# A change to a kernel

A Trainium2 kernel in Tile for eight cores. Each change is traced through the code before it is run; then its result is given, and at the end why.

## The inputs

From the reference program:

~~~python
kernel_name = 'mk_seq_postln_d1_jaxref_r8_7a7bdb'
~~~

The reference program's inputs, by name, type and shape, before any split over the cores:

~~~text
L0_attn_x: bfloat16 [4, 1024, 128]
L0_attn_time_decay: bfloat16 [128]
L0_attn_time_first: bfloat16 [128]
L0_attn_time_mix_k: bfloat16 [1, 1, 128]
L0_attn_time_mix_v: bfloat16 [1, 1, 128]
L0_attn_time_mix_r: bfloat16 [1, 1, 128]
L0_attn_W_key: bfloat16 [128, 128]
L0_attn_W_value: bfloat16 [128, 128]
L0_attn_W_receptance: bfloat16 [128, 128]
L0_attn_W_output: bfloat16 [128, 128]
L0_ffn_centroids: bfloat16 [8, 128]
L0_ffn_routing_bias: bfloat16 [8]
L0_ffn_Wfc_r: bfloat16 [8, 512, 128]
L0_ffn_Wproj_r: bfloat16 [8, 128, 512]
L0_ffn_Wfc_sh: bfloat16 [2, 512, 128]
L0_ffn_Wproj_sh: bfloat16 [2, 128, 512]
~~~

## The kernel

This version passes the check below.

~~~python
import numpy as np
import concourse.bass as bass
import concourse.tile as tile
from concourse import mybir
BF = mybir.dt.bfloat16
F32 = mybir.dt.float32
I32 = mybir.dt.int32
U32 = mybir.dt.uint32
ALU = mybir.AluOpType
ACT = mybir.ActivationFunctionType
ENG = mybir.EngineType
ALL8 = ("core_a", "core_b", "hbm")
GROUPS = [list(range(8))]
T = 512
NG = 4
C = 128
NC = T // C
RCLAMP = 40.0
ORDER = [
    1, 0, 5, 10, 2, 3, 17, 4, 12, 9, 14, 6, 13, 15, 19, 7, 8, 11, 16, 18, 29, 25, 42, 46, 21, 30, 37, 23, 38,
    22, 33, 39, 40, 20, 24, 43, 51, 26, 27, 28, 47, 52, 77, 58, 31, 32, 54, 45, 59, 35, 78, 41, 44, 34, 55, 53,
    56, 48, 67, 57, 65, 60, 36, 71, 79, 80, 81, 69, 72, 73, 66, 95, 112, 61, 64, 114, 68, 85, 74, 75, 62, 99,
    63, 70, 76, 86, 82, 87, 88, 49, 89, 90, 83, 84, 118, 143, 103, 94, 91, 115, 141, 146, 142, 92, 50, 93, 252,
    253, 255, 144, 145, 147, 148, 149, 180, 185, 219, 258, 256, 261, 150, 181, 119, 259, 151, 262, 120, 152,
    153, 154, 264, 116, 182, 121, 183, 221, 122, 267, 270, 265, 268, 271, 254, 273, 257, 279, 274, 155, 186,
    117, 222, 187, 220, 156, 157, 276, 277, 123, 280, 224, 260, 263, 266, 269, 184, 158, 188, 159, 282, 283,
    124, 225, 226, 285, 223, 272, 275, 189, 190, 161, 125, 227, 288, 286, 289, 278, 281, 291, 284, 131, 294,
    292, 295, 126, 297, 287, 191, 192, 300, 165, 298, 301, 290, 127, 193, 128, 194, 303, 228, 229, 230, 293,
    306, 195, 196, 304, 307, 309, 310, 160, 197, 231, 296, 299, 200, 312, 198, 162, 315, 232, 199, 201, 233,
    313, 236, 237, 302, 305, 129, 163, 316, 318, 319, 308, 321, 132, 133, 164, 324, 311, 314, 322, 325, 327,
    130, 166, 167, 168, 317, 320, 234, 170, 169, 238, 330, 333, 134, 135, 136, 239, 137, 240, 171, 328, 202,
    203, 138, 139, 323, 336, 326, 235, 329, 205, 140, 204, 331, 334, 332, 339, 337, 340, 342, 335, 338, 345,
    172, 173, 241, 174, 348, 343, 346, 341, 344, 351, 347, 243, 206, 207, 349, 208, 175, 176, 177, 178, 179,
    354, 352, 355, 357, 350, 360, 353, 242, 209, 210, 244, 211, 245, 212, 246, 213, 214, 215, 216, 217, 218,
    363, 356, 358, 361, 364, 366, 367, 359, 369, 362, 370, 365, 247, 248, 372, 249, 250, 368, 371, 251, 373,
    374, 375, 376, 377, 378, 379, 380, 105,
]
ENGINES = (
    "-------------------ddd-a-a----a------apda---ppda--a-a-pp---adp-a-a-d--p--pa--p--d--d----------------"
    "p-p--d---p-p--p-d----d------------p-------------ddppp-a----------------pp---------------------------"
    "-----p--------d-----------------------d------dp-------p-dp----p---d-----p----p---a--------------dd--"
    "-------dpp-p---p----------d-d-d-----p------------------------------"
)
def input_shard_spec():
    return {
        "L0_attn_x": (("core_a", "core_b"), None, None),
        "L0_ffn_Wfc_r": (ALL8, None, None),
        "L0_ffn_Wproj_r": (ALL8, None, None),
        "L0_ffn_Wfc_sh": (None, ALL8, None),
        "L0_ffn_Wproj_sh": (None, None, ALL8),
    }
def kernel(tc, ins, outs):
    nc = tc.nc
    V, S, P_, G = nc.vector, nc.scalar, nc.tensor, nc.gpsimd
    out = outs[0]
    x = ins["L0_attn_x"]
    def vec(n):
        t = ins["L0_attn_" + n]
        v = t[0, 0, :] if len(t.shape) == 3 else t[:]
        return v.rearrange("(p o) -> p o", o=1)
    with (
        tc.sbuf_pool(name="const", bufs=1) as cp,
        tc.sbuf_pool(name="work", bufs=1) as wp,
        tc.sbuf_pool(name="hbuf", bufs=12) as hb_pool,
        tc.psum_pool(name="pup", bufs=3) as pu,
        tc.psum_pool(name="pone", bufs=5) as po,
        tc.manual_schedule(engines={ENG.PE, ENG.DVE, ENG.Activation, ENG.Pool, ENG.SP}),
    ):
        def const(shape, dt, name):
            return cp.tile(shape, dt, name=name)
        def one(shape, dt, name):
            return po.tile(shape, dt, name=name, tag="one")
        def upt(shape, dt, name):
            return pu.tile(shape, dt, name=name, tag="up")
        x0 = const([128, NG, 128], BF, "x0")
        x1h = const([128, NG, 128], BF, "x1h")
        wraw = const([128, 4, 128], BF, "wraw")
        vecs = {n: const([128, 1], BF, n) for n in ("time_decay", "time_first", "time_mix_k", "time_mix_v", "time_mix_r")}
        pidt = const([128, 1], U32, "pidt")
        fraw = const([128, 5, 128], BF, "fraw")
        praw = const([128, 5, 128], BF, "praw")
        craw = const([8, 128], BF, "craw")
        biasb = const([128, 8], BF, "biasb")
        ident = const([128, 128], BF, "ident")
        identf = const([128, 128], F32, "identf")
        center = const([128, 128], BF, "center")
        ramp = const([128, T], F32, "ramp")
        epsb = const([128, 1], F32, "epsb")
        floor = const([128, 1], F32, "floor")
        ln2 = const([128, 1], F32, "ln2")
        mhalf = const([128, 1], F32, "mhalf")
        def load_vec(eng, n):
            eng.dma_start(out=vecs[n][:], in_=vec(n))
        def load_w(i, n):
            nc.sync.dma_start(out=wraw[:, i, :], in_=ins["L0_attn_W_" + n][:, :])
        S.dma_start(out=x0[:], in_=x[0, 0:T, :].rearrange("(p g) c -> p g c", g=NG))
        load_vec(S, "time_decay")
        S.preload_act_table_set("natural_log_exp_and_others")
        nc.sync.dma_start(out=pidt[:], in_=nc.partition_id_tensor[:, :].partition_broadcast(128))
        nc.sync.dma_start(out=x1h[:], in_=x[0, T : 2 * T, :].rearrange("(p g) c -> p g c", g=NG))
        load_vec(nc.sync, "time_mix_k")
        load_w(1, "value")
        load_vec(nc.sync, "time_mix_v")
        nc.sync.dma_start(out=praw[:, 0:4, :], in_=ins["L0_ffn_Wproj_r"][0].rearrange("d (k f) -> d k f", k=4))
        load_w(2, "receptance")
        load_vec(nc.sync, "time_first")
        load_vec(nc.sync, "time_mix_r")
        load_w(3, "output")
        G.dma_start(out=wraw[:, 0, :], in_=ins["L0_attn_W_key"][:, :])
        def eye(t):
            G.memset(t[:], 0.0)
            G.affine_select(
                out=t[:], in_=t[:], compare_op=ALU.not_equal, fill=1.0, base=0, pattern=[[-1, 128]], channel_multiplier=1
            )
        eye(ident)
        G.dma_start(out=fraw[:, 0:4, :], in_=ins["L0_ffn_Wfc_r"][0].rearrange("(k p) d -> p k d", p=128))
        G.dma_start(out=fraw[:, 4, :], in_=ins["L0_ffn_Wfc_sh"][:, :, :].rearrange("n f d -> (n f) d"))
        G.dma_start(
            out=praw[:, 4, :].rearrange("d (n f) -> d n f", n=2),
            in_=ins["L0_ffn_Wproj_sh"][:, :, :].rearrange("n d f -> d n f"),
        )
        G.iota(ramp[:], [[-1, T]], base=T - 1, channel_multiplier=0, allow_small_or_imprecise_dtypes=True)
        eye(identf)
        G.memset(center[:], -1.0 / 256)
        G.affine_select(
            out=center[:], in_=center[:], compare_op=ALU.not_equal, fill=127.0 / 256, base=0, pattern=[[-1, 128]], channel_multiplier=1
        )
        G.dma_start(out=craw[:], in_=ins["L0_ffn_centroids"][:, :])
        G.dma_start(
            out=biasb[:], in_=ins["L0_ffn_routing_bias"][:].rearrange("(o e) -> o e", o=1).partition_broadcast(128)
        )
        xpT = const([128, T + 1], BF, "xpT")
        xoT = const([128, T + 1], BF, "xoT")
        dz = const([128, T], BF, "dz")
        V.memset(dz[:], 0.0)
        V.memset(xpT[:, 0:1], 0.0)
        V.memset(epsb[:], 1e-5)
        V.memset(floor[:], 41.0)
        V.memset(ln2[:], float(np.log(2.0)) - 40.0)
        V.memset(mhalf[:], -0.5)
        spin = upt([128, T], F32, "spin")
        def warm(n):
            for _ in range(n):
                P_.matmul(spin[:], dz[:, 0:128], dz[:], start=True, stop=True)
        warm(4)
        pe, dve, act, pool = "pe", "dve", "act", "pool"
        ops, order_in = {}, []
        def op(key, eng, dur, fn, deps=(), due=None, ring=None, uses=(), at=0.0):
            ops[key] = dict(eng=eng, dur=dur, fn=fn, deps=list(deps), due=due, ring=ring, uses=uses, at=at)
            order_in.append(key)
        sA, sB = slice(0, C), slice(C, T)
        mixf = {n: const([128, 2], F32, "mixf" + n) for n in "kvr"}
        w1 = {n: const([128, 128], BF, "w1" + n) for n in "kvr"}
        w2 = {n: const([128, 128], BF, "w2" + n) for n in "kvr"}
        wo = const([128, 128], BF, "wo")
        wrT = const([128, 128], BF, "wrT")
        f = const([128, 1], F32, "f")
        nf = const([128, 1], F32, "nf")
        ob = const([128, 1], F32, "ob")
        fi = const([128, 1], U32, "fi")
        i0 = const([128, 128], BF, "i0")
        i1 = const([128, 128], BF, "i1")
        wcol = const([128, 1], F32, "wcol")
        rampw = const([128, T], F32, "rampw")
        uw = const([128, 1], F32, "uw")
        rlim = const([128, 1], F32, "rlim")
        zn = wp.tile([128, T], F32, name="zn")
        noend = const([128, 1], F32, "noend")
        eb = const([128, 1], F32, "eb")
        O = wp.tile([128, T + 1], F32, name="O")
        ez = wp.tile([128, T], F32, name="ez")
        zj = wp.tile([128, T], F32, name="zj")
        wmine = const([128, 10, 128], BF, "wmine")
        wsh = const([128, 8, 2, 128], BF, "wsh")
        wrf = const([128, 8, 4, 128], BF, "wrf")
        wrp = const([128, 8, 4, 128], BF, "wrp")
        centT = const([128, 8], BF, "centT")
        d = wp.tile([128, T], F32, name="d")
        D3 = wp.tile([128, 3, T], F32, name="D3")
        E3 = wp.tile([128, 3, T], F32, name="E3")
        A2, B2, R = E3[:, 0, :], E3[:, 1, :], E3[:, 2, :]
        Q = wp.tile([128, T + 1], F32, name="Q")
        P = wp.tile([128, T + 1], F32, name="P")
        vs = wp.tile([128, T], BF, name="vs")
        tr = wp.tile([128, T], F32, name="tr")
        Bv = wp.tile([128, T], BF, name="Bv")
        num = wp.tile([128, T], F32, name="num")
        den = wp.tile([128, T], F32, name="den")
        lnd = wp.tile([128, T], F32, name="lnd")
        rec = wp.tile([128, T], F32, name="rec")
        rw = wp.tile([128, T], BF, name="rw")
        r0 = wp.tile([128, C], F32, name="r0")
        ps = {}
        def cols(c):
            return slice(c * C, (c + 1) * C), slice(c * C + 1, (c + 1) * C + 1), slice(c * C, c * C + 1)
        def scan_q(c):
            s, s1, c0 = cols(c)
            V.tensor_tensor_scan(Q[:, s1], A2[:, s], B2[:, s], Q[:, c0], op0=ALU.mult, op1=ALU.add)
        def scan_p(c):
            s, s1, c0 = cols(c)
            V.tensor_tensor_scan(P[:, s1], A2[:, s], Bv[:, s], P[:, c0], op0=ALU.mult, op1=ALU.add)
        def wkv_den(c, eng):
            s = cols(c)[0]
            eng.tensor_add(den[:, s], R[:, s], Q[:, s])
        def wkv_num(c, eng):
            s = cols(c)[0]
            eng.tensor_add(num[:, s], num[:, s], P[:, s])
        def wkv_rec(c):
            s = cols(c)[0]
            V.reciprocal(rec[:, s], den[:, s])
        def wkv_bv(c, eng):
            s = cols(c)[0]
            eng.tensor_mul(Bv[:, s], B2[:, s], vs[:, s])
        def wkv_rv(c, eng):
            s = cols(c)[0]
            eng.tensor_mul(num[:, s], R[:, s], vs[:, s])
        def wkv3(c):
            s = slice(c * C, (c + 1) * C)
            V.tensor_mul(rw[:, s], num[:, s], rec[:, s])
        biasf = const([128, 8], F32, "biasf")
        cc2 = const([128, 2, 8], BF, "cc2")
        wc2 = const([128, 2, 8], BF, "wc2")
        def split(dst, src, scale):
            V.tensor_scalar(dst[:, 0, :], src, scale, None, op0=ALU.mult)
            V.scalar_tensor_tensor(dst[:, 1, :], src, scale, dst[:, 0, :], op0=ALU.mult, op1=ALU.subtract)
        live = {}
        def cent1():
            live["cent"] = one([128, 2, 8], F32, "cent")
            P_.matmul(live["cent"][:, 0, :], center[:], centT[:], start=True, stop=True)
        def cent2():
            split(cc2, live["cent"][:, 0, :], 1.0)
        def cent3():
            for h in range(2):
                P_.matmul(live["cent"][:, 1, :], wraw[:, 3, :], cc2[:, h, :], start=(h == 0), stop=(h == 1))
        def cent4():
            split(wc2, live["cent"][:, 1, :], 0.5)
        gath = const([64, NC, 8, 2, 128], BF, "gath")
        x1 = [const([128, 128], F32, f"x1_{c}") for c in range(NC)]
        x1T = [const([128, 128], BF, f"x1T_{c}") for c in range(NC)]
        acc = [const([128, 128], F32, f"acc_{c}") for c in range(NC)]
        cws = [const([128, 8], F32, f"cw_{c}") for c in range(NC)]
        outt = [const([128, 128], BF, f"outt_{c}") for c in range(NC)]
        def ln_mv(tag):
            return const([128, 2], F32, "mv" + tag)
        def ln_stats(src, mv, tag):
            st = const([128, 6], F32, "st" + tag)
            V.bn_stats(st[:], src)
            V.bn_aggr(mv[:], st[:])
        def ln_rstd(mv, tag, act):
            rs = cp.tile([128, 2], F32, name="rs" + tag)
            if act:
                S.activation(rs[:, 0:1], mv[:, 1:2], ACT.Ln, bias=epsb[:])
                S.activation(rs[:, 1:2], rs[:, 0:1], ACT.Exp, scale=-0.5)
            else:
                V.tensor_scalar(rs[:, 0:1], mv[:, 1:2], 1e-5, None, op0=ALU.add)
                G.tensor_tensor(rs[:, 1:2], rs[:, 0:1], mhalf[:], op=ALU.pow)
            return rs
        def ln_norm(dst, src, mv, rs, eng=V):
            eng.tensor_scalar(dst, src, mv[:, 0:1], rs[:, 1:2], op0=ALU.subtract, op1=ALU.mult)
        def pre_a(c):
            pre = one([128, 136], F32, f"pre{c}")
            zp = pre[:, 0:128]
            P_.matmul(zp, xoT[:, 1 + c * C : 1 + (c + 1) * C], ident[:], start=True, stop=False)
            P_.matmul(zp, rw[:, c * C : (c + 1) * C], wo[:], start=False, stop=True)
            live["pre", c] = pre
            if c > 0:
                route_a(c)
        def bn1(c):
            live["st", c] = const([128, 6], F32, f"sta{c}")
            V.bn_stats(live["st", c][:], live["pre", c][:, 0:128])
        def bn2(c):
            live["mv", c] = const([128, 2], F32, f"mva{c}")
            V.bn_aggr(live["mv", c][:], live["st", c][:])
        def bn3(c):
            live["rs", c] = const([128, 2], F32, f"rsa{c}")
            V.tensor_scalar(live["rs", c][:, 0:1], live["mv", c][:, 1:2], 1e-5, None, op0=ALU.add)
        def bn4(c):
            rs = live["rs", c]
            G.tensor_tensor(rs[:, 1:2], rs[:, 0:1], mhalf[:], op=ALU.pow)
        def pre_c(c):
            ln_norm(x1[c][:], live["pre", c][:, 0:128], live["mv", c], live["rs", c])
        def pre_d(c):
            live["xtp", c] = one([128, 128], F32, f"xtp{c}")
            P_.transpose(live["xtp", c][:], x1[c][:], identf[:])
        def pre_e(c, e):
            (S.copy if e == act else V.tensor_copy)(x1T[c][:], live["xtp", c][:])
        def route_a(c):
            rp = live["pre", c][:, 128:136]
            cs = slice(c * C, (c + 1) * C)
            for h in range(2):
                P_.matmul(rp, xoT[:, 1 + c * C : 1 + (c + 1) * C], cc2[:, h, :], start=(h == 0), stop=False)
            for h in range(2):
                P_.matmul(rp, rw[:, cs], wc2[:, h, :], start=False, stop=(h == 1))
        def route_b(c):
            bal = const([128, 8], F32, f"bal{c}")
            V.scalar_tensor_tensor(
                bal[:], live["pre", c][:, 128:136], live["rs", c][:, 1:2], biasf[:], op0=ALU.mult, op1=ALU.add
            )
            live["bal", c] = bal
        def route_max(c):
            m8 = const([128, 8], F32, f"m8{c}")
            V.max(m8[:], live["bal", c][:])
            live["m8", c] = m8
        def route_sel(c):
            sel = const([128, 8], F32, f"sel{c}")
            V.tensor_scalar(sel[:], live.pop(("bal", c))[:], live.pop(("m8", c))[:, 1:2], 0.5, op0=ALU.is_ge, op1=ALU.mult)
            live["sel", c] = sel
        def route_th(c):
            th = const([128, 8], F32, f"th{c}")
            S.activation(th[:], live["pre", c][:, 128:136], ACT.Tanh, scale=live["rs", c][:, 1:2])
            live["th", c] = th
        def route_sum(c):
            th, sel = live["th", c], live["sel", c]
            sth = const([128, 8], F32, f"sth{c}")
            ts = const([128, 1], F32, f"ts{c}")
            V.tensor_tensor_reduce(
                out=sth[:], in0=sel[:], in1=th[:], scale=-0.5, scalar=0.0, op0=ALU.mult, op1=ALU.add, accum_out=ts[:]
            )
            live["route", c] = (th, sel, ts)
        def route_c(c):
            th, sel, ts = live["route", c]
            t2 = const([128, 8], F32, f"t2{c}")
            S.activation(t2[:], th[:], ACT.Tanh, scale=0.5, bias=ts[:])
            live["t2", c] = t2
        def route_d(c):
            th, sel, ts = live.pop(("route", c))
            V.scalar_tensor_tensor(cws[c][:], live.pop(("t2", c))[:], 1.0, sel[:], op0=ALU.add, op1=ALU.mult)
        units = [(c, u) for c in range(NC) for u in (range(10) if c < NC - 1 else (2, 3, 4, 5, 6, 7, 8, 9, 0, 1))]
        def up(i):
            c, u = units[i]
            ps = upt([128, 4, C], F32, "up")
            for q in range(4):
                w = wsh[:, u * 4 + q, 0, :] if u < 2 else wrf[:, u - 2, q, :]
                P_.matmul(ps[:, q, :], w, x1T[c][:], start=True, stop=True)
            live["ps", i] = ps
        def gelu(i):
            hb = hb_pool.tile([128, 4, C], BF, name="hb", tag="hb")
            S.activation(hb[:], live.pop(("ps", i))[:], ACT.Gelu)
            live["hb", i] = hb
        def accinit(c):
            V.scalar_tensor_tensor(acc[c][:], x1[c][:], 2.0, live["accp", c][:], op0=ALU.mult, op1=ALU.add)
        def groups(c):
            return [(e, 1) for e in range(8)] if c == NC - 1 else [(0, 4), (4, 4)]
        def down(i):
            c, u = units[i]
            hb = live.pop(("hb", i))
            if u < 2:
                if u == 0:
                    live["accp", c] = one([128, 128], F32, f"accp{c}")
                accp = live["accp", c]
                for q in range(4):
                    P_.matmul(accp[:], hb[:, q, :], wsh[:, u * 4 + q, 1, :], start=(u == 0 and q == 0), stop=(u == 1 and q == 3))
                return
            e = u - 2
            for e0, n in groups(c):
                if e0 <= e < e0 + n:
                    break
            if e == e0:
                live["pd"] = one([128, n, 128], F32, "pd")
            pd = live["pd"]
            for q in range(4):
                P_.matmul(pd[:, e - e0, :], hb[:, q, :], wrp[:, e, q, :], start=(q == 0), stop=(q == 3))
            if e != e0 + n - 1:
                return
            live["pd", c, e0] = pd
        odd = const([128, 128], F32, "odd")
        def combine1(c, e):
            pd, a = live.pop(("pd", c, e))[:, 0, :], (acc[c], odd)[e % 2]
            if e == 1:
                V.tensor_scalar(a[:], pd, cws[c][:, e : e + 1], None, op0=ALU.mult)
            else:
                V.scalar_tensor_tensor(a[:], pd, cws[c][:, e : e + 1], a[:], op0=ALU.mult, op1=ALU.add)
        def comb1(c, e0):
            prod = const([128, 4, 128], F32, f"prod{c}_{e0}")
            V.tensor_tensor(
                prod[:], live["pd", c, e0][:], cws[c][:, e0 : e0 + 4].unsqueeze(2).to_broadcast([128, 4, 128]), op=ALU.mult
            )
            live["prod", c, e0] = prod
        def comb2(c, e0, eng):
            prod = live["prod", c, e0]
            eng.tensor_add(prod[:, 0:2, :], prod[:, 0:2, :], prod[:, 2:4, :])
        def comb3(c, e0, eng):
            prod = live["prod", c, e0]
            eng.tensor_add(prod[:, 0, :], prod[:, 0, :], prod[:, 1, :])
        def comb4(c, e0, eng):
            eng.tensor_add(acc[c][:], acc[c][:], live["prod", c, e0][:, 0, :])
        def fin1(c):
            live["stb", c] = const([128, 6], F32, f"stb{c}")
            V.bn_stats(live["stb", c][:], acc[c][:])
        def fin2(c):
            live["mvb", c] = const([128, 2], F32, f"mvb{c}")
            V.bn_aggr(live["mvb", c][:], live["stb", c][:])
        def fin3(c):
            live["rsb", c] = const([128, 2], F32, f"rsb{c}")
            V.tensor_scalar(live["rsb", c][:, 0:1], live["mvb", c][:, 1:2], 1e-5, None, op0=ALU.add)
        def fin4(c):
            rs = live["rsb", c]
            G.tensor_tensor(rs[:, 1:2], rs[:, 0:1], mhalf[:], op=ALU.pow)
        def rstd1(key, mvkey, c):
            live[key, c] = const([128, 2], F32, f"{key}{c}")
            S.activation(live[key, c][:, 0:1], live[mvkey, c][:, 1:2], ACT.Ln, bias=epsb[:])
        def rstd2(key, c):
            S.activation(live[key, c][:, 1:2], live[key, c][:, 0:1], ACT.Exp, scale=-0.5)
        def fin5(c, eng):
            ln_norm(outt[c][:], acc[c][:], live["mvb", c], live["rsb", c], eng)
        def fin6(c):
            if c == 0:
                live["oc"] = tc.collective(replica_groups=GROUPS, shared_outs=[gath[:, q] for q in range(NC)], sems=NC)
                live["occ"] = live["oc"].__enter__()
            cc = live["occ"]
            pairs = outt[c][:].rearrange_multi_partition("(q j) f -> q j f", j=2)
            inc = cc.remote_dma_broadcast_einops(gath[:, c], pairs, remote_sem=cc.sems[c], repeat="R q j f -> S q R j f")
            cc.wait_inc(cc.sems[c], inc, acquire=[gath[:, c]])
            if c == LN:
                live["oc"].__exit__(None, None, None)
            o4 = out[:, :, :].rearrange("b (s c q j) d -> c q (b s) (j d)", q=C // 2, j=2, s=2)
            nc.sync.dma_start(out=o4[c], in_=gath[:, c].rearrange("q r j d -> q r (j d)"))
        def on(engines):
            return V if engines == dve else S
        def copy_on(dst, src):
            def run(e):
                (V.tensor_copy if e == dve else S.copy)(dst, src())
            return run
        def mul_on(dst, src, scale):
            def run(e):
                if e == dve:
                    V.tensor_scalar(dst, src(), scale, None, op0=ALU.mult)
                else:
                    S.activation(dst, src(), ACT.Copy, scale=scale)
            return run
        def mul_on2(dst, src, scale):
            def run(e):
                if e == act:
                    S.activation(dst, src, ACT.Identity, scale=scale)
                else:
                    V.tensor_scalar(dst, src, scale, None, op0=ALU.mult)
            return run
        def r0_(e):
            if e == act:
                S.activation(r0[:], ps["r"][:, sA], ACT.Relu, bias=floor[:])
            else:
                V.tensor_scalar(r0[:], ps["r"][:, sA], 41.0, 0.0, op0=ALU.add, op1=ALU.max)
        def vg(e):
            return V if e == dve else G
        dp = (dve, pool)
        def untok(dst, name):
            S.copy(dst[:, 1:].rearrange("c (p g) -> c p g", g=NG), ps[name][:].rearrange("c (g p) -> c p g", g=NG))
        def tpx_():
            ps["tpx"] = upt([128, T], BF, "tpx")
            for g in range(NG):
                P_.transpose(ps["tpx"][:, g * 128 : (g + 1) * 128], x0[:, g, :], ident[:])
        def txo_():
            t = ps["txo"] = upt([128, T], F32, "txo")
            for g in range(NG):
                P_.matmul(t[:, g * 128 : (g + 1) * 128], x0[:, g, :], i0[:], start=True, stop=False)
                P_.matmul(t[:, g * 128 : (g + 1) * 128], x1h[:, g, :], i1[:], start=False, stop=True)
        def wtrans(i, n):
            ps["tp" + n] = one([128, 128], BF, "tpw" + n)
            P_.transpose(ps["tp" + n][:], wraw[:, i, :], ident[:])
        def proj(n, w, src):
            ps[n] = one([128, T], F32, n)
            P_.matmul(ps[n][:], w1[w][:], src[:, 1 : T + 1], start=True, stop=False)
            P_.matmul(ps[n][:], w2[w][:], src[:, 0:T], start=False, stop=True)
        def mix(n, eng, h):
            if h == 0:
                eng.tensor_copy(mixf[n][:, 0:1], vecs["time_mix_" + n][:])
            else:
                eng.tensor_scalar(mixf[n][:, 1:2], vecs["time_mix_" + n][:], -1.0, 1.0, op0=ALU.mult, op1=ALU.add)
        def tpw5(name, raw):
            ps[name] = upt([128, 5, 128], BF, name)
            for i in range(5):
                P_.transpose(ps[name][:, i, :], raw[:, (i + 4) % 5, :], ident[:])
        incs, gather = [], tc.collective(replica_groups=GROUPS, shared_outs=[wsh[:], wrf[:], wrp[:]], sems=3)
        def send(n):
            cc = live["cc"]
            dst, lo, hi = ((wsh, 0, 2), (wrf, 2, 6), (wrp, 6, 10))[n]
            incs.append((cc.sems[n], cc.remote_dma_broadcast_einops(
                dst[:].rearrange("p r k f -> p r (k f)"),
                wmine[:, lo:hi, :].rearrange("p k f -> p (k f)"),
                remote_sem=cc.sems[n], repeat="R p f -> S p R f",
            ), dst))
            if n == 2:
                for s_, inc, dst in incs:
                    cc.wait_inc(s_, inc, acquire=[dst[:]])
                gather.__exit__(None, None, None)
        live["cc"] = gather.__enter__()
        TS = lambda out, in0, s1, s2=None, op0=ALU.mult, op1=None: (
            V.tensor_scalar(out, in0, s1, s2, op0=op0, op1=op1) if op1 is not None else V.tensor_scalar(out, in0, s1, s2, op0=op0)
        )
        either = (act, dve)
        op("tpx", pe, 0.43, tpx_, ring=("up", ("tpx",)), uses=[("tpx",)], at=11.5)
        op("fi", dve, 0.07, lambda: TS(fi[:], pidt[:], 1, op0=ALU.bitwise_and), at=10.75)
        op("f", dve, 0.07, lambda: V.tensor_copy(f[:], fi[:]), ["fi"])
        op("i1", dve, 0.16, lambda: TS(i1[:], ident[:], f[:]), ["f"])
        op("i0", dve, 0.26, lambda: V.scalar_tensor_tensor(
            i0[:], ident[:], f[:], ident[:], op0=ALU.mult, op1=ALU.subtract, reverse1=True), ["f"])
        op("xpT", act, 0.48, lambda: untok(xpT, "tpx"), ["tpx"], uses=[("tpx",)])
        op("txo", pe, 0.86, txo_, ["i0", "i1"], ring=("up", ("txo",)), uses=[("txo",)], at=12.05)
        op("xoT0", dve, 0.13, lambda: TS(xoT[:, 0:1], xpT[:, T : T + 1], f[:]), ["xpT", "f"])
        op("xoT", act, 0.48, lambda: untok(xoT, "txo"), ["txo", "xoT0"], uses=[("txo",)])
        op("tpk", pe, 0.11, lambda: wtrans(0, "k"), ring=("one", ("tpk",)), uses=[("tpk",)], at=11.75)
        op("wcol0", act, 0.09, lambda: S.activation(wcol[:], vecs["time_decay"][:], ACT.Exp), at=12.1)
        op("wcol", dve, 0.07, lambda: TS(wcol[:], wcol[:], -1.0), ["wcol0"])
        for h in range(2):
            op(("mixk", h), dve, 0.07, lambda h=h: mix("k", V, h), at=12.2)
            op(("wk", h), dve, 0.19, lambda h=h: TS((w1, w2)[h]["k"][:], ps["tpk"][:], mixf["k"][:, h : h + 1]),
               [("mixk", h), "tpk"], uses=[("tpk",)])
        op("nf", dve, 0.07, lambda: TS(nf[:], f[:], -1.0), ["f"])
        op("ob", dve, 0.07, lambda: TS(ob[:], f[:], -1.0, 1e38, op0=ALU.add, op1=ALU.mult), ["f"])
        op("rampw", either, (0.61, 0.4), mul_on2(rampw[:], ramp[:], wcol[:]), ["wcol"])
        op("kp", pe, 0.85, lambda: proj("kp", "k", xpT), [("wk", 0), ("wk", 1), "xpT"], ring=("one", ("kp",)), uses=[("kp",)])
        op("k", pe, 0.43, lambda: proj("k", "k", xoT), [("wk", 0), ("wk", 1), "xoT"], ring=("one", ("k",)), uses=[("k",)])
        op("tpv", pe, 0.06, lambda: wtrans(1, "v"), ring=("one", ("tpv",)), uses=[("tpv",)], at=12.7)
        op("tpr", pe, 0.06, lambda: wtrans(2, "r"), ring=("one", ("tpr",)), uses=[("tpr",)], at=14.2)
        op("uw", dve, 0.07, lambda: V.tensor_add(uw[:], vecs["time_first"][:], wcol[:]), ["wcol"], at=14.4)
        op("rlim", dve, 0.07, lambda: TS(rlim[:], uw[:], -1.0, RCLAMP, op0=ALU.mult, op1=ALU.add), ["uw"])
        for h in range(2):
            op(("mixv", h), dp, (0.07, 0.15), lambda e, h=h: mix("v", vg(e), h), at=13.45)
            op(("wv", h), either, 0.25, lambda e, h=h: mul_on((w1, w2)[h]["v"][:], lambda: ps["tpv"][:], mixf["v"][:, h : h + 1])(e),
               [("mixv", h), "tpv"], uses=[("tpv",)])
            op(("mixr", h), dp, (0.07, 0.15), lambda e, h=h: mix("r", vg(e), h), at=14.45)
            op(("wr", h), dp, (0.1, 0.57), lambda e, h=h: vg(e).tensor_scalar((w1, w2)[h]["r"][:], wrT[:], mixf["r"][:, h : h + 1], None, op0=ALU.mult),
               [("mixr", h), "wrT"])
        op("wrT", either, 0.18, copy_on(wrT[:], lambda: ps["tpr"][:]), ["tpr"], uses=[("tpr",)])
        op("v", pe, 0.43, lambda: proj("v", "v", xoT), [("wv", 0), ("wv", 1), "xoT"], ring=("one", ("v",)), uses=[("v",)])
        op("vp", pe, 0.43, lambda: proj("vp", "v", xpT), [("wv", 0), ("wv", 1), "xpT"], ring=("one", ("vp",)), uses=[("vp",)])
        op("r", pe, 0.43, lambda: proj("r", "r", xoT), [("wr", 0), ("wr", 1), "xoT"], ring=("one", ("r",)), uses=[("r",)])
        op("zn", dve, 0.62, lambda: V.tensor_tensor_reduce(
            out=zn[:], in0=ps["kp"][:], in1=rampw[:], scale=-1.0, scalar=3e38, op0=ALU.add, op1=ALU.min, accum_out=noend[:]),
            ["kp", "rampw"], uses=[("kp",)])
        op("O0", dve, 0.13, lambda: TS(O[:, 0:1], noend[:], nf[:], ob[:], op0=ALU.mult, op1=ALU.add), ["zn", "nf", "ob"])
        op("eb", dve, 0.07, lambda: V.tensor_add(eb[:], noend[:], ob[:]), ["zn", "ob"])
        op("ez", act, 0.7, lambda: S.activation(ez[:], zn[:], ACT.Exp, scale=-1.0, bias=eb[:], accum_out=Q[:, 0:1]), ["eb"])
        op("zj", dve, 0.62, lambda: V.scalar_tensor_tensor(
            zj[:], ez[:], 1.0, ps["vp"][:], op0=ALU.mult, op1=ALU.mult, accum_out=P[:, 0:1]), ["ez", "vp"], uses=[("vp",)])
        op("tpf", pe, 0.28, lambda: tpw5("tpf", fraw), ring=("up", ("tpf",)), uses=[("tpf",)], at=13.65)
        op("tpq", pe, 0.28, lambda: tpw5("tpq", praw), ring=("up", ("tpq",)), uses=[("tpq",)], at=14.4)
        op(("wm", 0), either, 0.18, copy_on(wmine[:, 0, :], lambda: ps["tpf"][:, 0, :]), ["tpf"], uses=[("tpf",)])
        op(("wm", 1), either, 0.18, copy_on(wmine[:, 1, :], lambda: ps["tpq"][:, 0, :]), ["tpq"], uses=[("tpq",)])
        def words(dst, src):
            def run(e):
                if e == dve:
                    V.tensor_copy(dst().rearrange("p k f -> p (k f)").bitcast(I32), src().rearrange("p k f -> p (k f)").bitcast(I32))
                else:
                    S.copy(dst(), src())
            return run
        op(("wm", 2), either, (0.48, 0.4), words(lambda: wmine[:, 2:6, :], lambda: ps["tpf"][:, 1:5, :]), ["tpf"], uses=[("tpf",)])
        op(("wm", 3), either, (0.48, 0.4), words(lambda: wmine[:, 6:10, :], lambda: ps["tpq"][:, 1:5, :]), ["tpq"], uses=[("tpq",)])
        op(("send", 0), pool, 0.2, lambda: send(0), [("wm", 0), ("wm", 1)], due=16.3)
        op(("send", 1), pool, 0.2, lambda: send(1), [("wm", 2), ("send", 0)], due=18)
        op(("send", 2), pool, 0.2, lambda: send(2), [("wm", 3), ("send", 1)], due=19.5)
        for h, lo, hi, z in (("A", 0, C, 1.0), ("B", C, T, 2.0)):
            s = slice(lo, hi)
            big = h == "B"
            op("O" + h, dve, 0.91 if big else 0.38, lambda lo=lo, hi=hi: V.tensor_tensor_scan(
                O[:, lo + 1 : hi + 1], wcol[:].to_broadcast([128, hi - lo]), ps["k"][:, lo:hi], O[:, lo : lo + 1],
                op0=ALU.add, op1=ALU.max), ["k", "OA" if big else "O0"], uses=[("k",)])
            op("d" + h, dve, 0.53 if big else 0.26, lambda s=s: V.scalar_tensor_tensor(
                d[:, s], O[:, s], wcol[:], ps["k"][:, s], op0=ALU.add, op1=ALU.subtract, reverse1=True), ["O" + h], uses=[("k",)])
            op("dneg" + h, dp, (0.27, 1.15) if big else (0.14, 0.49), lambda e, s=s: vg(e).tensor_scalar(D3[:, 1, s], d[:, s], 0.0, None, op0=ALU.min), ["d" + h])
            op("dpos" + h, dp, (0.27, 1.15) if big else (0.14, 0.49), lambda e, s=s: vg(e).tensor_scalar(D3[:, 0, s], d[:, s], -1.0, 0.0, op0=ALU.mult, op1=ALU.min), ["d" + h])
            op("dlim" + h, dp, (0.33, 1.4) if big else (0.2, 0.57), lambda e, s=s: vg(e).tensor_scalar(D3[:, 2, s], d[:, s], rlim[:], uw[:], op0=ALU.min, op1=ALU.add), ["d" + h, "rlim"])
            op("E" + h, act, 1.05 if big else 0.41, lambda s=s: S.activation(E3[:, :, s], D3[:, :, s], ACT.Exp), ["dneg" + h, "dpos" + h, "dlim" + h])
            op("vs" + h, either, 0.4 if big else 0.18, copy_on(vs[:, s], lambda s=s: ps["v"][:, s]), ["v"], uses=[("v",)])
        op(("bv", 0), dp, (0.2, 0.38), lambda e: wkv_bv(0, vg(e)), ["EA", "vsA"])
        op(("rv", 0), dp, (0.2, 0.38), lambda e: wkv_rv(0, vg(e)), ["EA", "vsA"])
        op(("q", 0), dve, 0.38, lambda: scan_q(0), ["EA", "EA", "ez"])
        op(("p", 0), dve, 0.38, lambda: scan_p(0), ["EA", ("bv", 0), "zj"])
        op(("den", 0), dp, (0.2, 0.41), lambda e: wkv_den(0, vg(e)), [("q", 0), "EA"])
        op(("num", 0), dp, (0.2, 0.41), lambda e: wkv_num(0, vg(e)), [("p", 0), ("rv", 0)])
        op("r0", either, (0.25, 0.2), r0_, ["r"], uses=[("r",)])
        op("r1", act, 0.29, lambda: S.activation(r0[:], r0[:], ACT.Exp, scale=-1.0, bias=floor[:]), ["r0"])
        op("den2", dve, 0.26, lambda: V.scalar_tensor_tensor(
            lnd[:, sA], r0[:], 1.0, den[:, sA], op0=ALU.add, op1=ALU.mult), ["r1", ("den", 0)])
        op("lnd", act, 0.2, lambda: S.activation(lnd[:, sA], lnd[:, sA], ACT.Ln, scale=float(np.exp(-40.0))), ["den2"])
        op(("rec", 0), act, 0.29, lambda: S.activation(rec[:, sA], lnd[:, sA], ACT.Exp, scale=-1.0, bias=ln2[:]), ["lnd"])
        op(("rw", 0), dve, 0.2, lambda: wkv3(0), [("num", 0), ("rec", 0)])
        op("tpo", pe, 0.06, lambda: wtrans(3, "o"), ring=("one", ("tpo",)), uses=[("tpo",)], at=14.95)
        op("wo", either, 0.18, mul_on(wo[:], lambda: ps["tpo"][:], 0.5), ["tpo"], uses=[("tpo",)])
        def cps_():
            ps["cps"] = one([128, 8], BF, "cps")
            P_.transpose(ps["cps"][:], craw[:], ident[0:8, 0:8])
        op("cps", pe, 0.03, cps_, ring=("one", ("cps",)), uses=[("cps",)], at=15.6)
        op("centT", either, 0.08, copy_on(centT[:], lambda: ps["cps"][:]), ["cps"], uses=[("cps",)])
        op("cent1", pe, 0.03, cent1, ["centT"], ring=("one", ("cent",)), uses=[("cent",)])
        op("cent2", dve, 0.35, cent2, ["cent1"], uses=[("cent",)])
        op("cent3", pe, 0.03, cent3, ["cent2"], uses=[("cent",)], at=0.0)
        op("cent4", dve, 0.35, cent4, ["cent3"], uses=[("cent",)])
        op("biasf", dp, (0.07, 0.19), lambda e: vg(e).tensor_scalar(biasf[:], biasb[:], 0.5, None, op0=ALU.mult), at=16.3)
        op(("zp", 0), pe, 0.22, lambda: pre_a(0), [("rw", 0), "wo"], ring=("one", ("pre", 0)), uses=[("pre", 0)])
        op(("bn1", 0), dve, 0.2, lambda: bn1(0), [("zp", 0)], uses=[("pre", 0)])
        op(("bn2", 0), dve, 0.07, lambda: bn2(0), [("bn1", 0)])
        op(("bn3", 0), act, 0.19, lambda: rstd1("rs", "mv", 0), [("bn2", 0)])
        op(("bn4", 0), act, 0.19, lambda: rstd2("rs", 0), [("bn3", 0)])
        op(("norm", 0), dve, 0.32, lambda: pre_c(0), [("bn4", 0)], uses=[("pre", 0)])
        op(("xtp", 0), pe, 0.14, lambda: pre_d(0), [("norm", 0)], ring=("one", ("xtp", 0)), uses=[("xtp", 0)])
        op(("x1T", 0), either, (0.18, 0.2), lambda e: pre_e(0, e), [("xtp", 0)], uses=[("xtp", 0)])
        op("tbl", act, 1.28, lambda: S.preload_act_table_set("gelu_and_others"),
           ["EB", "EB", "EB", ("bn4", 0), ("rec", 0), "ez", ("wm", 3), ("wm", 2), "vsB", "wo"])
        for n, t in ((10, 16.9), (10, 20.4)):
            for j in range(n):
                op(("warm", t, j), pe, 0.22, lambda: warm(1), at=t + j * 0.23, due=t + j * 0.23 + 0.6)
        RATE = 0.53
        TF = 23.6
        LN = NC - 1
        def tanh(lo, hi):
            S.activation(tr[:, lo:hi], ps["r"][:, lo:hi], ACT.Tanh, scale=0.5)
        op("tanh1", act, 0.2, lambda: tanh(C, 2 * C), ["tbl", "r"], uses=[("r",)])
        op("tanh", act, 0.3, lambda: tanh(2 * C, T), ["tbl", "r"], uses=[("r",)])
        op("tr1", dp, (0.2, 0.81), lambda e: vg(e).tensor_scalar(tr[:, 2 * C :], tr[:, 2 * C :], 1.0, None, op0=ALU.add), ["tanh"])
        for c in range(NC):
            def k_(n, c=c):
                return (n, c)
            def f_(g, *a):
                return lambda: g(*a)
            P0 = [("pre", c)]
            if c > 0:
                s = cols(c)[0]
                prev = [("q", c - 1), "EB", "EB"]
                prevp = [("p", c - 1)]
                op(("bv", c), dp, (0.2, 0.38), lambda e, c=c: wkv_bv(c, vg(e)), ["EB", "vsB"])
                op(("rv", c), dp, (0.2, 0.38), lambda e, c=c: wkv_rv(c, vg(e)), ["EB", "vsB"])
                op(("q", c), dve, 0.38, f_(scan_q, c), prev)
                op(("den", c), dp, (0.2, 0.41), lambda e, c=c: wkv_den(c, vg(e)), [("q", c), "EB"])
                op(("rec", c), dve, 0.87, f_(wkv_rec, c), [("den", c)])
                op(("p", c), dve, 0.38, f_(scan_p, c), prevp + [("bv", c)])
                op(("num", c), dp, (0.2, 0.41), lambda e, c=c: wkv_num(c, vg(e)), [("p", c), ("rv", c)])
                if c == 1:
                    op(("ntr", c), dve, 0.26, lambda s=s: V.scalar_tensor_tensor(
                        num[:, s], tr[:, s], 1.0, num[:, s], op0=ALU.add, op1=ALU.mult), [("num", c), "tanh1"])
                else:
                    op(("ntr", c), dp, (0.2, 0.41), lambda e, s=s: vg(e).tensor_mul(num[:, s], num[:, s], tr[:, s]), [("num", c), "tr1"])
                op(("rw", c), dve, 0.2, f_(wkv3, c), [("ntr", c), ("rec", c)])
                op(("zp", c), pe, 0.22, f_(pre_a, c), [("rw", c), "cent4"], ring=("one", ("pre", c)), uses=P0)
                op(("bn1", c), dve, 0.2, f_(bn1, c), [("zp", c)], uses=P0)
                op(("bn2", c), dve, 0.07, f_(bn2, c), [("bn1", c)])
                op(("bn3", c), dve, 0.07, f_(bn3, c), [("bn2", c)])
                op(("bn4", c), pool, 0.51, f_(bn4, c), [("bn3", c)])
                op(("norm", c), dve, 0.32, f_(pre_c, c), [("bn4", c)], uses=P0)
                op(("xtp", c), pe, 0.14, f_(pre_d, c), [("norm", c)], ring=("one", ("xtp", c)), uses=[("xtp", c)])
                op(("x1T", c), either, (0.18, 0.2), lambda e, c=c: pre_e(c, e), [("xtp", c)], uses=[("xtp", c)])
            N = [("norm", c)]
            B4 = [("bn4", c)]
            if c == 0:
                op(("ra", 0), pe, 0.08, f_(route_a, 0), [("zp", 0), "cent4"], uses=P0)
                B4 = B4 + [("ra", 0)]
            op(("rb", c), dve, 0.14, f_(route_b, c), B4 + ["biasf"], uses=P0)
            op(("max", c), dve, 0.08, f_(route_max, c), [("rb", c)])
            op(("sel", c), dve, 0.13, f_(route_sel, c), [("max", c)])
            op(("th", c), act, 0.15, f_(route_th, c), [("rb", c), "tbl"], uses=P0)
            op(("sum", c), dve, 0.1, f_(route_sum, c), [("sel", c), ("th", c)])
            op(("t2", c), act, 0.19, f_(route_c, c), [("sum", c)])
            op(("cw", c), dve, 0.08, f_(route_d, c), [("t2", c)])
            t0 = TF + c * 10 * RATE
            if c < LN:
                op(("ai", c), dve, 0.2, f_(accinit, c), N + [("down", c * 10 + 1)], uses=[("accp", c)], due=t0 + 6 * RATE)
                for g, e0 in enumerate((0, 4)):
                    last = ("down", c * 10 + 5 + e0)
                    lag = t0 + (5 + e0 + 4) * RATE
                    prior = ("c4", c, 0) if g else ("ai", c)
                    op(("c1", c, e0), dve, 0.6, f_(comb1, c, e0), [last, ("cw", c)], uses=[("pd", c, e0)], due=lag - 0.8)
                    op(("c2", c, e0), dp, (0.33, 0.68), lambda e, c=c, e0=e0: comb2(c, e0, vg(e)), [("c1", c, e0)], due=lag)
                    op(("c3", c, e0), dp, (0.2, 0.41), lambda e, c=c, e0=e0: comb3(c, e0, vg(e)), [("c2", c, e0)], due=lag + 0.8)
                    op(("c4", c, e0), dp, (0.2, 0.41), lambda e, c=c, e0=e0: comb4(c, e0, vg(e)), [("c3", c, e0), prior], due=lag + 1.3)
                fd = t0 + 16 * RATE
                op(("f1", c), dve, 0.2, f_(fin1, c), [("c4", c, 4)])
                op(("f2", c), dve, 0.07, f_(fin2, c), [("f1", c)])
                op(("f3", c), dve, 0.07, f_(fin3, c), [("f2", c)])
                op(("f4", c), pool, 0.51, f_(fin4, c), [("f3", c)])
                op(("f5", c), dp, (0.26, 0.76), lambda e, c=c: fin5(c, vg(e)), [("f4", c)], due=fd)
                op(("f6", c), pool, 0.3, f_(fin6, c), [("f5", c)], due=fd + 0.5)
            else:
                op("a0", dp, (0.14, 0.49), lambda e, c=c: vg(e).tensor_scalar(acc[c][:], x1[c][:], 2.0, None, op0=ALU.mult), N)
                for e in range(8):
                    op(("k1", e), dve, 0.26, f_(combine1, c, e), [("down", c * 10 + e), ("cw", c)] + ([("k1", e - 2)] if e > 1 else ["a0"] if e == 0 else []),
                       uses=[("pd", c, e)], due=t0 + (e + 3) * RATE)
        for i, (c, u) in enumerate(units):
            X = [("x1T", c)]
            op(("up", i), pe, 0.265, f_(up, i), X, ring=("up", ("ups", i)), uses=[("ups", i)])
            op(("gelu", i), act, 0.48, f_(gelu, i), [("up", i), ("gelu", i - 1) if i else "tbl"], uses=[("ups", i)], due=TF + i * RATE)
            ring, tile = None, ("accp", c) if u < 2 else None
            if u == 0:
                ring = ("one", tile)
            if u >= 2:
                e = u - 2
                e0 = e if c == LN else e // 4 * 4
                tile = ("pd", c, e0)
                if e == e0:
                    ring = ("one", tile)
            op(("down", i), pe, 0.265, f_(down, i), [("gelu", i)] + ([("down", i - 1)] if i else []), ring=ring, uses=[tile], due=TF + 0.9 + i * RATE)
        op("tbl2", act, 1.28, lambda: S.preload_act_table_set("natural_log_exp_and_others"), [("gelu", 39)])
        op("join", dve, 0.2, lambda: V.tensor_add(acc[LN][:], acc[LN][:], odd[:]), [("k1", 6), ("k1", 7)])
        op("last", dve, 0.2, lambda: V.tensor_add(acc[LN][:], acc[LN][:], live["accp", LN][:]), [("down", 39), "join"], uses=[("accp", LN)])
        op(("f1", LN), dve, 0.2, lambda: fin1(LN), ["last"])
        op(("f2", LN), dve, 0.07, lambda: fin2(LN), [("f1", LN)])
        op(("f3", LN), act, 0.19, lambda: rstd1("rsb", "mvb", LN), [("f2", LN), "tbl2"])
        op(("f4", LN), act, 0.09, lambda: rstd2("rsb", LN), [("f3", LN)])
        op(("f5", LN), dve, 0.26, lambda: fin5(LN, V), [("f4", LN)])
        op(("f6", LN), pool, 0.6, lambda: fin6(LN), [("f5", LN)])
        for j, e_ in zip(ORDER, ENGINES):
            o = ops[order_in[j]]
            if isinstance(o["eng"], tuple):
                o["fn"]({"a": act, "d": dve, "p": pool}[e_])
            else:
                o["fn"]()
~~~

## The check

Each version is built for the chip and then run in the instruction-level simulator with its race detector on. The run must end, and the outputs must be finite and agree with the reference within bounds. A version can fail by a data race, a semaphore race, a deadlock, NaN or inf, wrong values, a read of memory that it has not written, or a refusal by the build. The simulator fills memory that was never written with NaN and refuses most reads of bytes that still belong to an earlier tile. Tile gives a tile its slot at its first write; tiles of one tag take their slots in the order in which the code first writes them, while other ready work may be reordered; a deadlock over slots is found when the kernel is built.

## Change 1, to the kernel above

~~~diff
--- before.py
+++ after.py
@@ -17,29 +17,29 @@
 NC = T // C
 RCLAMP = 40.0
 ORDER = [
-    1, 0, 5, 10, 2, 3, 17, 4, 12, 9, 14, 6, 13, 15, 19, 7, 8, 11, 16, 18, 29, 25, 42, 46, 21, 30, 37, 23, 38,
-    22, 33, 39, 40, 20, 24, 43, 51, 26, 27, 28, 47, 52, 77, 58, 31, 32, 54, 45, 59, 35, 78, 41, 44, 34, 55, 53,
-    56, 48, 67, 57, 65, 60, 36, 71, 79, 80, 81, 69, 72, 73, 66, 95, 112, 61, 64, 114, 68, 85, 74, 75, 62, 99,
-    63, 70, 76, 86, 82, 87, 88, 49, 89, 90, 83, 84, 118, 143, 103, 94, 91, 115, 141, 146, 142, 92, 50, 93, 252,
-    253, 255, 144, 145, 147, 148, 149, 180, 185, 219, 258, 256, 261, 150, 181, 119, 259, 151, 262, 120, 152,
-    153, 154, 264, 116, 182, 121, 183, 221, 122, 267, 270, 265, 268, 271, 254, 273, 257, 279, 274, 155, 186,
-    117, 222, 187, 220, 156, 157, 276, 277, 123, 280, 224, 260, 263, 266, 269, 184, 158, 188, 159, 282, 283,
-    124, 225, 226, 285, 223, 272, 275, 189, 190, 161, 125, 227, 288, 286, 289, 278, 281, 291, 284, 131, 294,
-    292, 295, 126, 297, 287, 191, 192, 300, 165, 298, 301, 290, 127, 193, 128, 194, 303, 228, 229, 230, 293,
-    306, 195, 196, 304, 307, 309, 310, 160, 197, 231, 296, 299, 200, 312, 198, 162, 315, 232, 199, 201, 233,
-    313, 236, 237, 302, 305, 129, 163, 316, 318, 319, 308, 321, 132, 133, 164, 324, 311, 314, 322, 325, 327,
-    130, 166, 167, 168, 317, 320, 234, 170, 169, 238, 330, 333, 134, 135, 136, 239, 137, 240, 171, 328, 202,
-    203, 138, 139, 323, 336, 326, 235, 329, 205, 140, 204, 331, 334, 332, 339, 337, 340, 342, 335, 338, 345,
-    172, 173, 241, 174, 348, 343, 346, 341, 344, 351, 347, 243, 206, 207, 349, 208, 175, 176, 177, 178, 179,
-    354, 352, 355, 357, 350, 360, 353, 242, 209, 210, 244, 211, 245, 212, 246, 213, 214, 215, 216, 217, 218,
-    363, 356, 358, 361, 364, 366, 367, 359, 369, 362, 370, 365, 247, 248, 372, 249, 250, 368, 371, 251, 373,
-    374, 375, 376, 377, 378, 379, 380, 105,
+    27, 0, 1, 2, 4, 3, 16, 17, 14, 12, 10, 9, 15, 5, 13, 7, 6, 8, 11, 18, 19, 25, 37, 23, 42, 44, 46, 38, 24,
+    31, 22, 33, 39, 20, 43, 45, 79, 21, 51, 29, 28, 32, 47, 52, 55, 58, 54, 48, 53, 59, 30, 36, 26, 35, 34, 40,
+    41, 95, 49, 56, 99, 67, 61, 77, 57, 65, 100, 71, 69, 66, 80, 81, 72, 73, 96, 64, 68, 60, 62, 101, 74, 75,
+    70, 76, 78, 86, 63, 82, 87, 88, 89, 90, 142, 94, 115, 83, 84, 118, 85, 143, 91, 92, 141, 146, 93, 144, 220,
+    98, 145, 147, 148, 252, 50, 253, 255, 256, 180, 119, 258, 259, 122, 149, 120, 182, 221, 261, 150, 151, 152,
+    262, 264, 265, 183, 153, 154, 184, 181, 267, 121, 270, 155, 254, 273, 185, 257, 186, 260, 116, 117, 187,
+    268, 271, 274, 276, 156, 279, 277, 263, 266, 157, 158, 222, 219, 280, 224, 159, 161, 282, 283, 269, 285,
+    286, 272, 275, 278, 188, 189, 123, 225, 226, 223, 288, 291, 190, 281, 191, 294, 192, 126, 124, 125, 131,
+    193, 194, 289, 284, 132, 292, 295, 227, 297, 298, 127, 128, 160, 162, 287, 290, 133, 300, 303, 129, 293,
+    296, 197, 301, 304, 306, 195, 196, 309, 228, 307, 310, 229, 230, 198, 199, 163, 164, 299, 302, 312, 313,
+    315, 318, 305, 166, 308, 316, 321, 319, 311, 314, 231, 130, 134, 135, 136, 170, 232, 236, 137, 237, 324,
+    317, 233, 200, 167, 171, 172, 327, 320, 322, 325, 328, 239, 201, 204, 330, 168, 323, 326, 333, 165, 331,
+    339, 202, 238, 240, 138, 139, 234, 235, 334, 336, 203, 337, 340, 243, 169, 241, 329, 332, 335, 205, 342,
+    343, 345, 173, 174, 175, 176, 338, 341, 209, 210, 242, 206, 348, 346, 349, 344, 351, 352, 354, 207, 208,
+    347, 244, 350, 246, 177, 178, 357, 211, 355, 212, 140, 360, 358, 361, 245, 353, 247, 213, 179, 363, 364,
+    356, 248, 366, 367, 214, 215, 216, 217, 359, 249, 369, 370, 372, 362, 365, 368, 371, 250, 218, 251, 373,
+    374, 375, 376, 377, 378, 379, 380,
 ]
 ENGINES = (
-    "-------------------ddd-a-a----a------apda---ppda--a-a-pp---adp-a-a-d--p--pa--p--d--d----------------"
-    "p-p--d---p-p--p-d----d------------p-------------ddppp-a----------------pp---------------------------"
-    "-----p--------d-----------------------d------dp-------p-dp----p---d-----p----p---a--------------dd--"
-    "-------dpp-p---p----------d-d-d-----p------------------------------"
+    "p------------------d-p---aa--p-a---a---pdpa-p-p-d-a-a---------p-ad-adpd----a-pd---d-a-------p-----d-"
+    "--p-dpp--p------p---------------p---p--------d--pp---------d-pd---------------pp----------------p---"
+    "---p----p--p-------d-------------------------pp-----------dpd---------d----------p-d-----dp--------d"
+    "------d-p-------pd-----d-p-p------------------p--------------------"
 )
 def input_shard_spec():
     return {
@@ -479,9 +479,9 @@
                 wmine[:, lo:hi, :].rearrange("p k f -> p (k f)"),
                 remote_sem=cc.sems[n], repeat="R p f -> S p R f",
             ), dst))
+            s_, inc, dst = incs[-1]
+            cc.wait_inc(s_, inc, acquire=[dst[:]])
             if n == 2:
-                for s_, inc, dst in incs:
-                    cc.wait_inc(s_, inc, acquire=[dst[:]])
                 gather.__exit__(None, None, None)
         live["cc"] = gather.__enter__()
         TS = lambda out, in0, s1, s2=None, op0=ALU.mult, op1=None: (
~~~

### Trace

1. Hunks.
 - `ORDER`: a new permutation of op indices. It sets issue order on every engine, and the first-write order of tags `up` (3 slots), `one` (5 slots) and `hb` (12 slots).
 - `ENGINES`: a new letter per position for ops whose engine is a choice.
 - `send`: `cc.wait_inc(s_, inc, acquire=[dst[:]])` now follows each of the three sends instead of all three after the last. It touches `cc.sems[0..2]`, `wsh`, `wrf`, `wrp`.

2. Index map, counted from the `op` calls. 0 is tpx, 20 k, 36 r, 48 to 50 the sends, 51 to 57 half A, 58 to 64 half B, 86 zp0, 94 tbl, 95 to 114 warms, 118 to 140 chunk 0, 141 to 179 chunk 1, 180 to 218 chunk 2, 219 to 251 chunk 3. `up i`, `gelu i`, `down i` are 252+3i, 253+3i, 254+3i. 372 is tbl2 and 380 the last f6. The list's end at 380 agrees. Of 381 ops 20 are warms; the new list uses six (95, 99, 100, 96, 101, 98), so 361+6 = 367. The four `ENGINES` strings give 100+100+100+67 = 367, so `zip` drops nothing.

3. Do the letters land on choice ops? Position 0 is op 27 (mixr, dp), letter `p`. Position 19 is op 18 (rampw, either), `d`. Positions 25 and 26 are 44 and 46, `a a`. Position 42 is 47, `a`; position 62 is 61, `p`; position 92 is 142, `p`; position 98 is 85, `d`. The whole first string matches. Pool letters can only go to `dp` ops, whose operands are SBUF tiles (`d`, `D3`, `B2`, `vs`, `prod`, `acc`), so GpSimd, which the Trainium skill's PSUM page bars from PSUM, never reads it.

4. Is any value read before the op that writes it is traced? Front: 2 precedes 4, 3, 16, 17; 5 precedes 7, then 6, 8; 10, 11, 18, 19, then 37. 31 and 27 precede 28 and 32, with 33 before both. 25 and 29 precede 26 and 30, then 35 and 34 follow. 23, 24 precede 55. 39, 40 precede 41 and 67. 53, 54, 55 precede 56; 57 precedes 65 and 66; 72, 69 precede 73; 74, 75, 70 precede 76; 78 precedes 86. 60, 61, 62 precede 63. 82, 83, 84 precede 118 and 150. No inversion in the front part.

5. Chunks. Chunk 1: 142, 143, 141, 146, 144, 145, 147, 148 with tanh1 (115) before 148. Chunk 2: 187 needs 117, and 116, 117 stand just ahead. Chunk 3: 225 follows 224 and 220; 226 follows 117; 227 follows 223. Routing: 121 and 122 precede 123; 160 precedes 162; 199, 200 precede 201; 238, 239 precede 240. `accinit` overwrites `acc`, so must precede every c4: 126 before 130 and 134; 165 before 169 and 173; 204 before 208 and 212. Each holds. Chunk 0 takes `c1(0,4)` (131) before `c1(0,0)` (127); both only add through separate `prod` tiles, and 135 follows 130 and 134. 243 precedes 244; 245 precedes 247.

6. Downs share `live["pd"]`. Do they run in index order? 254, 257, 260, 263, 266, 269, 272 ... 362, 365, 368, 371: yes. 131 follows 281 (down 9), 127 follows 269, 166 follows 299, 170 follows 311, 205 follows 329, 209 follows 341. Each `pd` key is set when popped or read.

7. Slots of `one`. First writes: tpk, kp, tpr, k, cps fill five; tpv follows 15, 13, 37 and 33, which end tpk, kp and tpr. At v the holders are cps, r, vp, v. At cent: r, v, tpo, cent. At down 2 (260): r, pre1, accp0, pd. The tightest place is down 16 (302): pre2, pre3, accp1, pd(1,0), pd(1,4), exactly five, with xtp2 ended by 196 earlier. The next taker is down 20 (314), accp2; 166, earlier in the list, ends pd(1,0), so five again. Then down 22 (320) follows 170 and 200, which end pd(1,4) and pre2. No allocation needs a release listed after it.

8. Slots of `up`. `spin` holds one until its last warm, 98, which precedes up 0 (252). tpx, txo: tpf (42) follows 5, tpq (43) follows 8. From 252 three slots serve the ups. Up 7 (273) leaves 5, 6, 7 pending, with gelu 4 (265) earlier. Up 14 (294) leaves 12, 13, 14, after gelu 11 (286). Up 25 (327) leaves 23, 24, 25, after 319. Up 29 (339) is issued before up 28 (336); pending are 27 and 29, then 334 ends 27. Keys `live["ps", i]` keep them apart. The last, up 39, follows 367. `hb` never nears 12 pending.

9. Does an Exp or Ln run under the wrong table? 94 follows 63, 75, 89, 90, 40. Chunks 1 to 3 use `bn3`/`bn4` on Vector and Pool. 372 follows 370 (gelu 39) and precedes 377, 378. No.

10. The moved waits. Up 0 (252) now precedes send 2 (50), so it reads `wsh` before `gather.__exit__`. Under the old waits `acquire` of `wsh` would come too late for this order. Now send 0 (48) ends with `cc.wait_inc(cc.sems[0], inc, acquire=[wsh])`, listed long before 252. `wrf` is first read by up 2 (258), after send 1 (49) and its wait. `wrp` is first read by down 2 (260), after 50. Reading an acquired buffer while the collective is open is also what `fin6` does: it acquires `gath[:, c]`, and `nc.sync.dma_start(out=o4[c], ...)` reads it before the exit at `LN` for c = 0 to 2.

11. Can the waits block each other across cores? Send 0 needs 44 and 45, which need local transposes only; send 1 needs 46, send 2 needs 47. No core needs another's later send to issue an earlier one, so each wait is met in turn. Each send has its own semaphore and one wait, so no wait can be met by another send's increments. The collective's internals are not printed. Output: 140, 179, 218, 380 keep c = 0 first, for `__enter__`, and LN last; 140 follows 50.

12. PSUM groups. `pre0` gets `ra` (118) after zp0 closed; its `start` clears only bits, as the PSUM page of the Trainium skill states, and columns 0 to 127 accumulate no more. `accp` and each `pd` own their banks, and within `pd` one expert's four matmuls finish before the next starts.

13. Weighing. No inversion, slot cycle or unordered read turned up. The riskiest new access is PE reading `wsh` in up 0 before the third send; the line that closes it is `cc.wait_inc(s_, inc, acquire=[dst[:]])` right after each send. The remaining doubt lies in the unprinted collective and in the later engine letters, checked less fully. The forecast is a pass.

Verdict before the run: it passes the check (chance of passing: 88 in 100).

### Result

The version passed the check.

## Why change 1 passed

A near version failed with a data race:

~~~text
concourse.bass_interp.WorkerRaceCondition: Worker process crashed during simulation: 1 (exit code 1), 2 (exit code 1), 3 (exit code 1), 4 (exit code 1), 5 (exit code 1), 7 (exit code 1), 8 (exit code 1)
Worker 1 raised bass_rust.RaceCondition: Multi-core race on wsh_206: prior op issued by core 0, current op issued by core 0 (detected on core 0)
READ(wsh_206) without proper synchronization with prior op WRITE(wsh_206) that updates collective_0_88 to 2, but this READ only waited on collective_0_88 >= 0.
[cut]
~~~

From that version to this one:

~~~diff
--- before.py
+++ after.py
@@ -480,7 +480,7 @@
                 remote_sem=cc.sems[n], repeat="R p f -> S p R f",
             ), dst))
+            s_, inc, dst = incs[-1]
+            cc.wait_inc(s_, inc, acquire=[dst[:]])
             if n == 2:
-                for s_, inc, dst in incs:
-                    cc.wait_inc(s_, inc, acquire=[dst[:]])
                 gather.__exit__(None, None, None)
         live["cc"] = gather.__enter__()
~~~

The new `ORDER` puts index 252, up 0, ahead of index 50, the third send. `up` reads `wsh` through `w = wsh[:, u * 4 + q, 0, :] if u < 2`, so PE now reads a buffer filled by the remote pushes before the third `send` is traced.

What keeps this right is the pair `s_, inc, dst = incs[-1]` and `cc.wait_inc(s_, inc, acquire=[dst[:]])`, run in every `send`. As called here, without `block_collective=True`, `wait_inc` executes nothing; it announces the count, and later accesses of the acquired buffer wait for it. Announced at send 0 (index 48), it stands before up 0, so that matmul waits.

The near version keeps `for s_, inc, dst in incs:` under `if n == 2:`. There the announcement for `wsh` is traced after up 0, which gets no wait. Its message says so: a READ of `wsh_206` "only waited on collective_0_88 >= 0", against a WRITE that updates the semaphore to 2. The message does not name the reading instruction; up 0's matmul is likely. The first kernel lists 50 before 252, so its late loop was early enough.

On a chip. No chip run of this version is shown, and a pass in the simulator leaves that open.

The trace in hindsight. The forecast was right. Step 10 decided it: "Under the old waits `acquire` of `wsh` would come too late for this order" is what the near version's message reports. Step 11 left the collective's internals open and treats the three waits as met in turn; `wait_inc` itself holds no engine here, while later accesses of the acquired buffer do wait, so step 11's argument that no core needs another's later send to issue an earlier one is still needed. Step 13's doubt about engine letters is settled by the pass in the simulator only. Recounted: 20 warms with six listed, 361+6 = 367 entries, 100+100+100+67 letters, and the five `one` slots at down 16; these hold.

To carry over. When a reorder moves a read of a collective's buffer earlier, check that the `wait_inc` acquiring that buffer is traced before the read, since only accesses traced after it wait for the count.
